# A change to a kernel

A Trainium2 kernel in raw Bass. Each change is traced through the code before it is run; then its result is given, and at the end why.

## The inputs

From the reference program:

~~~python
kernel_name = 'mk_gnn_preln_d1_gnn_r32_5bd920'
_drawn_inputs = setup_inputs
def setup_inputs(seed: int=0):
    np.random.seed(seed)
    _w = jnp.asarray
    def _rec_inputs():
        import jax
        import jax.numpy as jnp
        _gk = jax.random.key(seed)
        x = -0.0005121 + 1.001 * jax.random.normal(jax.random.fold_in(_gk, 1), (3125, 64), jnp.float32)
        _s = jax.random.randint(jax.random.fold_in(_gk, 2), (25000,), 0, 3125, jnp.int32)
        _d = jax.random.randint(jax.random.fold_in(_gk, 3), (25000,), 0, 3125, jnp.int32)
        _loop = jnp.arange(3125, dtype=jnp.int32)
        src = jnp.concatenate([_s, _d, _loop])
        dst = jnp.concatenate([_d, _s, _loop])
        _o = jnp.argsort(dst, stable=True)
        src = src[_o]
        dst = dst[_o]
        edge_attr_3 = 0.000669165 + 0.999965 * jax.random.normal(jax.random.fold_in(_gk, 11), (53125, 3), jnp.float32)
        return (x, src, dst, edge_attr_3)
    x, src, dst, edge_attr_3 = _rec_inputs()
    def _L0_gnn_setup():
        import jax, jax.numpy as jnp
        import numpy as np
        N_NODES = 50000
        N_EDGES = 25000
        IN_NF = 64
        HID_NF = 64
        OUT_NF = 64
        def _linear_init(key, fan_in, fan_out):
            kw, kb = jax.random.split(key)
            bound = 1.0 / np.sqrt(fan_in)
            W = jax.random.uniform(kw, (fan_in, fan_out), jnp.float32, -bound, bound)
            b = jax.random.uniform(kb, (fan_out,), jnp.float32, -bound, bound)
            return (W, b)
        key = jax.random.key(seed)
        ks = jax.random.split(key, 9)
        h = jax.random.normal(ks[0], (N_NODES, IN_NF), jnp.float32)
        edges_index = jax.random.randint(ks[1], (2, N_EDGES), 0, N_NODES, jnp.int64)
        coord_diff = jax.random.normal(ks[2], (N_EDGES, 3), jnp.float32)
        We1, be1 = _linear_init(ks[3], 2 * IN_NF + 1, HID_NF)
        We2, be2 = _linear_init(ks[4], HID_NF, HID_NF)
        Wa, ba = _linear_init(ks[5], HID_NF, 1)
        Wn1, bn1 = _linear_init(ks[6], HID_NF + IN_NF, HID_NF)
        Wn2, bn2 = _linear_init(ks[7], HID_NF, OUT_NF)
        return {'h': h, 'edges_index': edges_index, 'coord_diff': coord_diff, 'We1': We1, 'be1': be1, 'We2': We2, 'be2': be2, 'Wa': Wa, 'ba': ba, 'Wn1': Wn1, 'bn1': bn1, 'Wn2': Wn2, 'bn2': bn2}
    _L0_gnn_all = _L0_gnn_setup()
    _L0_gnn_in = {k: v for k, v in _L0_gnn_all.items() if k in ('We1', 'be1', 'We2', 'be2', 'Wa', 'ba', 'Wn1', 'bn1', 'Wn2', 'bn2')}
    del _L0_gnn_all
    return {'x': x, 'src': src, 'dst': dst, 'edge_attr_3': edge_attr_3, 'L0_gnn_We1': _L0_gnn_in['We1'], 'L0_gnn_be1': _L0_gnn_in['be1'], 'L0_gnn_We2': _L0_gnn_in['We2'], 'L0_gnn_be2': _L0_gnn_in['be2'], 'L0_gnn_Wa': _L0_gnn_in['Wa'], 'L0_gnn_ba': _L0_gnn_in['ba'], 'L0_gnn_Wn1': _L0_gnn_in['Wn1'], 'L0_gnn_bn1': _L0_gnn_in['bn1'], 'L0_gnn_Wn2': _L0_gnn_in['Wn2'], 'L0_gnn_bn2': _L0_gnn_in['bn2']}
def setup_inputs(seed=0):
    import zlib
    import numpy as np
    out = dict(_drawn_inputs(seed))
    spreads = {}
    factors = {'edge_attr_3': 200.0,
     'L0_gnn_be1': 200.0,
     'L0_gnn_Wa': 8.0,
     'L0_gnn_bn1': 3.535,
     'L0_gnn_be2': 47.144,
     'L0_gnn_We1': 8.0}
    for name, (base, spread) in spreads.items():
        noise = np.random.default_rng([zlib.crc32(name.encode()), seed]).standard_normal(out[name].shape)
        drawn = base * np.exp(spread * noise) if base else spread * noise
        out[name] = jnp.asarray(drawn.astype(out[name].dtype))
    for name, factor in factors.items():
        out[name] = (out[name] * factor).astype(out[name].dtype)
    return out
~~~

## The kernel

This version passes the check below. Parts that the changes do not touch are left out, as marked.

~~~python
import concourse.bass as bass
from concourse import mybir
from contextlib import ExitStack
import math
def graph_layer(nc, x, src, dst, edge_attr, We1, be1, We2, be2, Wa, ba, Wn1, bn1, Wn2, bn2, out):
    f32 = mybir.dt.float32
    i32 = mybir.dt.int32
    u32 = mybir.dt.uint32
    i16 = mybir.dt.int16
    bf16 = mybir.dt.bfloat16
    ALU = mybir.AluOpType
    ACT = mybir.ActivationFunctionType
    AX = mybir.AxisListType
    NODES, F = x.shape
    EDGES = src.shape[0]
    P = 128
    TILES = 4
    CH = TILES * P
    CHUNKS = -(-EDGES // CH)
    FULL = EDGES // CH
    REST = EDGES - FULL * CH
    SLOTS = 8
# ... lines 23 to 25 left out
    NP = 125
    NB = NODES // NP
    SPARE = 3136
    ROWS = SPARE + P
    ACCS = 2
    PER_ACC = TILES // ACCS
    EPS = 1e-5
    GROUP = 4
    GROUPS = [range(g, min(g + GROUP, NB)) for g in range(0, NB, GROUP)]
    PARTS = 3
    PF = PARTS * F
# ... lines 37 to 45 stand in the diff
    shares = [[(i, max(lo, i * NB) - i * NB, min(hi, (i + 1) * NB) - i * NB) for i in range(len(DENSE))
               if max(lo, i * NB) < min(hi, (i + 1) * NB)] for lo, hi in zip(cuts, cuts[1:])]
    SHARE = max(hi - lo for lo, hi in zip(cuts, cuts[1:]))
# ... lines 49 to 56 left out
    with ctx:
        def sb(name, shape, dt=f32):
            return ctx.enter_context(nc.sbuf_tensor(name, shape, dt))
        def pb(name, shape):
            return ctx.enter_context(nc.psum_tensor(name, shape, f32))
        def sem(name):
            return ctx.enter_context(nc.semaphore(name))
# ... lines 64 to 72 left out
        ident = sb("ident", [P, P])
# ... lines 74 to 77 left out
        limit = sb("limit", [P, 1])
        channel = sb("channel", [P, 1])
# ... lines 80 to 89 stand in the diff
        w_radial9 = sb("w_radial9", [PARTS * PARTS, F], bf16)
# ... lines 91 to 105 stand in the diff
        def part(columns, dt=f32):
            at = free[0]
            free[0] += columns
            v = arena[0:CHUNKS, at:at + columns]
# ... lines 110 to 120 left out
        half = SHARE * CH // 2
# ... lines 122 to 148 left out
        logit = [sb(f"logit{d}", [P, TILES]) for d in range(2)]
        att = [sb(f"att{d}", [P, TILES]) for d in range(2)]
# ... lines 151 to 174 stand in the diff
        dve_seq = sem("dve_seq")
        rows_made = sem("rows_made")
        rows_out = sem("rows_out")
        radial_out = sem("radial_out")
        cols_in_psum = sem("cols_in_psum")
        cols_taken = sem("cols_taken")
# ... lines 181 to 188 stand in the diff
        h_made = sem("h_made")
        hT_in_psum = sem("hT_in_psum")
        hT_taken = sem("hT_taken")
# ... lines 192 to 194 left out
        mid_made = sem("mid_made")
        parts_made = sem("parts_made")
# ... lines 197 to 237 left out
        scattered = [sem(f"scattered{k}") for k in range(ACCS)]
        aggs_in = [sem(f"aggs_in{k}") for k in range(2)]
# ... lines 240 to 242 left out
        aggT_taken = sem("aggT_taken")
# ... lines 244 to 246 left out
        y_made = sem("y_made")
        result_made = sem("result_made")
# ... lines 249 to 255 stand in the diff
            with engine.Fori(1, ROUNDS - 1) as n:
                for s in range(SLOTS):
# ... lines 258 to 267 stand in the diff
                                 parts[0:NP, own, :, :].rearrange("p b k f -> p b (k f)")).then_inc(done, 16)
        def ahead(n, s, steps):
# ... lines 270 to 276 left out
        def _(sp):
            sp.wait_ge(padded, 2)
            for flat, tile, done in ((dst, dst_i, edges_in), (src, src_i, edges_in)):
# ... lines 280 to 282 left out
                sp.dma_start(tile[FULL:CHUNKS, 0:REST],
                             flat[FULL * CH:EDGES].rearrange("(c e) -> c e", c=1)).then_inc(done, 16)
            sp.wait_ge(attr_padded, 1)
            v = edge_attr[0:FULL * CH, :].rearrange("(c e) k -> c e k", e=CH)
            sp.dma_start(attr[0:SPLIT, :, :], v[0:SPLIT, :, :]).then_inc(attr_in, 16)
# ... lines 288 to 293 stand in the diff
                             zeros_bf[0:F // 2, 0:(ROWS - NODES) * PF // (F // 2)]).then_inc(table_pads, 16)
            sp.wait_ge(rows_made, 2)
            sp.dma_start(dst_rows[:, :], dst_h[:, :]).then_inc(rows_out, 16)
# ... lines 297 to 303 stand in the diff
            def broadcast(rows, c, n):
                return rows[bass.ds(c, 1), :].to_broadcast([n, CH])
# ... lines 306 to 308 left out
            def load_window(c, s):
                first = sp.value_load(dst[bass.ds(c * CH, 1)].rearrange("(a b) -> a b", a=1),
                                      min_val=0, max_val=NODES - 1)
                sp.dma_start(window[s].rearrange("p k f -> p (k f)"),
                             b_table[bass.ds(first, WIN), :]).then_inc(win_in[s], 16)
# ... lines 314 to 326 left out
            for i in range(PARTS):
                sp.dma_start(w_radial9[PARTS * i:PARTS * (i + 1), :], w_radial_rows[:, :]).then_inc(w_rows_in, 16)
            store_tables(sp, 0, EARLY)
            store_radial()
            sp.wait_ge(radial_out, 16 * PARTS)
# ... lines 332 to 335 left out
            with sp.Fori(0, ROUNDS - 1) as n:
                for s in range(SLOTS):
                    c = n * SLOTS + s
                    for i, slot in enumerate(DENSE):
# ... lines 340 to 342 left out
                    sp.wait_ge(z1_made, c + 1)
# ... lines 344 to 359 stand in the diff
        def _(pool):
            nc.gpsimd.memset(ones[:, :], 1.0).then_inc(ones_made, 1)
            pool.wait_ge(ones_made, 1)
            nc.gpsimd.affine_select(out=ident[:, :], in_=ones[:, :], compare_op=ALU.is_equal, fill=0.0,
# ... lines 364 to 369 left out
            nc.gpsimd.tensor_copy(ident_bf[:, :], ident[:, :]).then_inc(consts, 1)
# ... lines 371 to 374 left out
            nc.gpsimd.tensor_tensor(attr2, attr, attr, ALU.mult).then_inc(squares_made, 1)
            pool.wait_ge(squares_made, 1)
            nc.gpsimd.tensor_tensor(radial, attr2[:, :, 0], attr2[:, :, 1], ALU.add).then_inc(squares_made, 1)
            pool.wait_ge(squares_made, 2)
            nc.gpsimd.tensor_tensor(radial, radial, attr2[:, :, 2], ALU.add).then_inc(radial_made, 1)
# ... lines 380 to 404 left out
            def step(n, s, before, after):
# ... lines 406 to 410 left out
                for j in range(TILES):
# ... lines 412 to 416 left out
                    if before or j >= ACCS:
                        pool.wait_ge(scattered[j % ACCS], after_scatters(c) + 16 * (j // ACCS))
                    met()
                    nc.gpsimd.indirect_dma_start(
# ... lines 421 to 423 left out
                        compute_op=ALU.add).then_inc(scattered[j % ACCS], 16)
# ... lines 425 to 428 left out
            pool.wait_ge(zeroed, 16 * ACCS)
            chunk_rounds(pool, step)
        @block.scalar
# ... lines 432 to 451 stand in the diff
            nc.scalar.activation(weight[:, :], weight[:, :], ACT.Exp).then_inc(weight_made, 1)
            act.wait_ge(std_made, 1)
            nc.scalar.activation(table_loaded[:, :], stat[:, 2, 0:1], ACT.Sigmoid)
            act.wait_ge(zeros_made, 1)
            for k in range(ACCS):
# ... lines 457 to 481 stand in the diff
                if g == 2:
                    act.wait_ge(radial_made, 1)
                    nc.scalar.copy(radial3[:, 0, :], radial).then_inc(radial_hi, 1)
                if g == 4:
                    act.wait_ge(radial_left, 1)
                    nc.scalar.copy(radial3[:, 1, :], attr2[:, :, 0]).then_inc(radial_mid, 1)
            mid(len(GROUPS) - 1)
            store_tables(act, EARLY, len(GROUPS))
            act.wait_ge(weights_in, LOADED_W)
            def dense_copy(n, i):
                act.wait_ge(dense_used, parts_until(n, DENSE[i]) + 1)
                for j in range(0, TILES, 2):
                    last = nc.scalar.copy(gath[DENSE[i]][:, j * PF:(j + 2) * PF], zt[j // 2][:, 0:2 * PF])
                last.then_inc(dense_copied, 1)
# ... lines 496 to 498 left out
            def sigmoid1(c, s):
                act.wait_ge(z1_made, c + 1)
                nc.scalar.activation(sig1[s % 2][:, :], z1[s % 2][0:F, :], ACT.Sigmoid,
                                     bias=be1_col[:, :]).then_inc(sig1_made, 1)
            sigmoid1(0, 0)
            def copy_sums(n, s, reused):
# ... lines 505 to 509 left out
                nc.scalar.copy(summed[s].rearrange("p t f -> p (t f)"), zs[s % 2][:, 0:TILES * (F + 1)]).then_inc(sum_copied, 1)
            def step(n, s, before, after):
# ... lines 512 to 516 left out
                nc.scalar.activation(sig2[d][:, :, :].rearrange("p t f -> p (t f)"), z2[d][:, 0:TILES * F],
                                     ACT.Sigmoid).then_inc(sig2_made, 1)
# ... lines 519 to 523 left out
                nc.scalar.activation(att[d][:, :], logit[d][:, :], ACT.Sigmoid,
                                     bias=ba_col[:, :]).then_inc(att_made, 1)
                act.wait_ge(att_made, c + 1)
                for j in range(TILES):
                    last = nc.scalar.mul(message[d][:, j, 0:F], e2[d][:, j, :], att[d][:, j:j + 1])
                last.then_inc(message_made, 1)
# ... lines 530 to 545 stand in the diff
            seq = [0]
            def link(ins):
                seq[0] += 1
                ins.then_inc(dve_seq, 1)
                dve.wait_ge(dve_seq, seq[0])
            nc.vector.memset(src_i[SPLIT:CHUNKS, :], NODES).then_inc(padded, 1)
# ... lines 552 to 557 stand in the diff
            nc.vector.tensor_scalar(weight[:, :], channel[:, :], -math.log(EDGE_BASE), (P // 2 - 1) * math.log(EDGE_BASE),
                                    ALU.mult, ALU.add).then_inc(weight_made, 1)
# ... lines 560 to 574 stand in the diff
            link(nc.vector.reciprocal(stat[:, 3, :], stat[:, 2, :]))
            link(nc.vector.tensor_tensor(stat[:, 4, :], stat[:, 3, :], stat[:, 3, :], ALU.mult))
            link(nc.vector.tensor_tensor(stat[:, 4, :], stat[:, 4, :], stat[:, 1, :], ALU.mult))
            link(nc.vector.tensor_scalar(stat[:, 4, :], stat[:, 4, :], -0.5, 1.5, ALU.mult, ALU.add))
            link(nc.vector.tensor_tensor(stat[:, 5, :], stat[:, 4, :], stat[:, 3, :], ALU.mult))
            for g, blocks in enumerate(GROUPS):
                own = slice(blocks[0], blocks[-1] + 1)
                nc.vector.scalar_tensor_tensor(
                    h[:, own, :], xc[:, own, :], 0.0,
                    stat[:, 5, own].rearrange("p (b a) -> p b a", a=1).to_broadcast([NP, len(blocks), F]),
                    ALU.max, ALU.mult).then_inc(h_made, 1)
# ... lines 586 to 602 left out
            def radial_stage(g):
                if g == 3:
                    dve.wait_ge(radial_hi, 1)
                    nc.vector.tensor_tensor(attr2[:, :, 0], radial, radial3[:, 0, :],
                                            ALU.subtract).then_inc(radial_left, 1)
                if g == 5:
                    dve.wait_ge(radial_mid, 1)
                    nc.vector.tensor_tensor(radial3[:, 2, :], attr2[:, :, 0], radial3[:, 1, :],
                                            ALU.subtract).then_inc(rows_made, 1)
# ... lines 612 to 615 left out
            def edge_columns():
                dve.wait_ge(spread_in_psum, 1)
                link(nc.vector.tensor_reduce(worst[:, :], z1[0][:, CHUNKS:2 * CHUNKS], axis=AX.X, op=ALU.max))
                link(nc.vector.tensor_scalar(fits[:, :], worst[:, :], (WIN - 1) / 2.0, None, ALU.is_le))
                nc.vector.tensor_copy(fits_i[0:1, 0:1], fits[0:1, 0:1]).then_inc(windows_known, 1)
                link(nc.vector.tensor_scalar(win_row[:, :], z1[0][:, 0:CHUNKS], channel[:, 0:1], 1.0, ALU.add, ALU.add))
                nc.vector.tensor_scalar(win_row[:, :], win_row[:, :], fits[:, 0:1], 1.0, ALU.mult,
                                        ALU.subtract).then_inc(windows_known, 1)
# ... lines 624 to 646 stand in the diff
                radial_stage(g)
            low(len(GROUPS) - 1)
            edge_columns()
            dve.wait_ge(weights_in, LOADED_W)
            dve.wait_ge(windows_known, 2)
            def dense_one_hots(n, w):
                at = 0
                for i, lo, hi in shares[w]:
                    if lo == 0:
                        dve.wait_ge(dense_in[i], 16 * (n + 1))
                    for b in range(lo, hi):
                        last = nc.vector.tensor_scalar(dense_onehot[w % 2][:, at, :], dense_src[i][:, :],
                                                       node_of[0:NP, b:b + 1], None, ALU.is_equal)
                        at += 1
                last.then_inc(dense_made, 1)
# ... lines 662 to 701 left out
            def step(n, s, before, after):
# ... lines 703 to 705 left out
                for j in range(TILES):
                    last = nc.vector.tensor_scalar(same[d][:, j, :], src_bc[s][:, j * P:(j + 1) * P],
# ... lines 708 to 712 left out
                nc.vector.tensor_tensor(e2[d][:, :, :].rearrange("p t f -> p (t f)"), z2[d][:, 0:TILES * F],
                                        sig2[d][:, :, :].rearrange("p t f -> p (t f)"), ALU.mult).then_inc(e2_made, 1)
                dve.wait_ge(e2_made, c + 1)
                nc.vector.tensor_tensor(ewa[d][:, :, :], e2[d][:, :, :],
                                        wa[:, :].rearrange("p (t f) -> p t f", t=1).to_broadcast([P, TILES, F]),
                                        ALU.mult).then_inc(ewa_made, 1)
# ... lines 719 to 721 left out
                nc.vector.tensor_reduce(logit[d][:, :], ewa[d][:, :, :], axis=AX.X, op=ALU.add).then_inc(logit_made, 1)
# ... lines 723 to 729 left out
            chunk_rounds(dve, step)
            scatter_rows(ROUNDS - 1, SLOTS - 1)
# ... lines 732 to 759 stand in the diff
                pe.wait_ge(diag_made, 1)
# ... lines 761 to 769 stand in the diff
            def h_transposed(g):
# ... lines 771 to 782 stand in the diff
                pe.wait_ge(hT_taken, g + 1)
# ... lines 784 to 796 stand in the diff
                if part == len(shares[w]):
                    return
                i, lo, hi = shares[w][part]
                at = sum(end - start for _, start, end in shares[w][:part])
# ... lines 801 to 808 left out
                for b in range(lo, hi):
                    for j in range(TILES):
                        last = nc.tensor.matmul(zt[j // 2][:, j % 2 * PF:(j % 2 + 1) * PF],
# ... lines 812 to 814 left out
                last.then_inc(dense_used, 1)
# ... lines 816 to 819 left out
            def first_layer(n, s):
# ... lines 821 to 838 left out
                for j in range(TILES):
                    for k in range(PARTS):
                        last = picked(s, gath[s], j, k)
                last.then_inc(z1_made, 1)
# ... lines 843 to 848 stand in the diff
                c = n * SLOTS + s
# ... lines 850 to 852 left out
                for j in range(TILES):
                    last = nc.tensor.matmul(zs[d][:, j * (F + 1):(j + 1) * (F + 1)], same[d][:, j, :],
                                            message[d][:, j, :], start=True, stop=True)
                last.then_inc(sum_made, 1)
            def step(n, s, before, after):
# ... lines 858 to 860 left out
                for j in range(TILES):
                    last = nc.tensor.matmul(z2[d][:, j * F:(j + 1) * F], e1[d][:, j * P:(j + 1) * P], we2[:, :],
                                            start=True, stop=True)
                last.then_inc(z2_made, 1)
# ... lines 865 to 872 left out
            chunk_rounds(pe, step)
# ... lines 874 to 905 stand in the diff
    import numpy as _np
# ... lines 907 to 919 left out
~~~

## The check

Each version is built for the chip and then run in the instruction-level simulator with its race detector on. The run must end, and the outputs must be finite and agree with the reference within bounds. A version can fail by a data race, a semaphore race, a deadlock, NaN or inf, wrong values, a read of memory that it has not written, or a refusal by the build. The simulator fills memory that was never written with NaN and refuses most reads of bytes that still belong to an earlier tile.

## Change 1, to the kernel above

~~~diff
--- before.py
+++ after.py
@@ -37,9 +37,11 @@
     DENSE = [2, 5, 7]
     DENSE_LEAD = 2
     EDGE_BASE = 3.0
+    PAIRS = -(-NB // 2)
+    NODE_PAIRS = [range(q, min(q + 4, PAIRS)) for q in range(0, PAIRS, 4)]
     EARLY = 4
-    X_HALVES = [slice(0, NB // 2), slice(NB // 2, NB)]
     SPLIT = 96
+    FINAL_HALVES = [slice(0, 16), slice(16, NB)]
     assert NP * NB == NODES and ROUNDS * SLOTS == CHUNKS and CHUNKS <= P and FULL == CHUNKS - 1
     assert NODES + WIN <= ROWS and NODES < SPARE and (ROWS * F) % P == 0
     cuts = [len(DENSE) * NB * w // SLOTS for w in range(SLOTS + 1)]
@@ -80,10 +82,10 @@
         node_of = sb("node_of", [P, NB])
         zeros = sb("zeros", [P, ROWS * F // P])
         zeros_bf = zeros.bitcast(bf16)
-        we1ab = sb("we1ab", [F, 2 * F])
+        we1ab = sb("we1ab", [2 * F, 2 * F])
         we2 = sb("we2", [F + 1, F])
-        wn1 = sb("wn1", [2 * F, F])
-        wn2 = sb("wn2", [F, F])
+        wn1 = sb("wn1", [2 * F, 2, 2 * F])
+        wn2 = sb("wn2", [2 * F, 2 * F])
         bn2_all = sb("bn2_all", [NP, F])
         w_radial = sb("w_radial", [1, 2, F])
         w_radial3 = sb("w_radial3", [1, PARTS, F], bf16)
@@ -91,15 +93,14 @@
         wa = sb("wa", [P, F])
         ba_col = sb("ba_col", [P, 1])
         be1_col = sb("be1_col", [F, 1])
-        bn1_col = sb("bn1_col", [F, 1])
+        bn1_col = sb("bn1_col", [2 * F, 1])
         xs = sb("xs", [NP, NB, F])
         xc = sb("xc", [NP, NB, F])
-        h = sb("h", [NP, NB, F])
+        h = sb("h", [NP, 2 * PAIRS, F])
         stat = sb("stat", [NP, 6, NB])
-        nodesT = sb("nodesT", [2 * F, NB * NP])
-        hT = nodesT[0:F, :]
-        a_parts = sb("a_parts", [P, NB, PARTS, F], bf16)
-        b_parts = sb("b_parts", [P, NB, PARTS, F], bf16)
+        hT = sb("hT", [2 * F, PAIRS * NP])
+        ab_parts = sb("ab_parts", [P, 2, NB, PARTS, F], bf16)
+        a_parts, b_parts = ab_parts[:, 0], ab_parts[:, 1]
         ab_left = [sb(f"ab_left{g}", [NP, GROUP, 2, F]) for g in range(2)]
         arena = sb("arena", [P, 5888])
         free = [0]
@@ -151,24 +152,28 @@
         same = [sb(f"same{d}", [P, TILES, P]) for d in range(2)]
         message = [sb(f"message{d}", [P, TILES, F + 1]) for d in range(2)]
         shift = [sb(f"shift{d}", [P, TILES]) for d in range(2)]
-        aggs = [v[0:NP, :, :, :].rearrange("p b k f -> p (b k f)").bitcast(f32)[:, 0:NB * F]
+        aggs = [v[0:NP, :, :, :].rearrange("p b k f -> p (b k f)").bitcast(f32)[:, 0:2 * PAIRS * F]
                 .rearrange("p (b f) -> p b f", f=F) for v in (a_parts, b_parts)]
-        sig3 = arena[0:F, 0:NB * NP]
-        final = sb("final", [P, NB * NP])
-        n1 = final[0:F, :]
+        aggT = sb("aggT", [2 * F, PAIRS * NP])
+        sig3 = arena[:, 0:PAIRS * NP]
+        final = sb("final", [P, SLOTS * TILES * PF // 2])
+        n1 = final[:, 0:PAIRS * NP]
         gath_b = [final[:, s * TILES * PF // 2:(s + 1) * TILES * PF // 2].bitcast(bf16) for s in range(SLOTS)]
         result = xc
         z1 = [pb(f"z1_{d}", [P, 512]) for d in range(2)]
         z2 = [pb(f"z2_{d}", [P, 512]) for d in range(2)]
         zs = [pb(f"zs_{d}", [P, 512]) for d in range(2)]
         zt = [pb(f"zt_{d}", [P, 512]) for d in range(2)]
-        NODE_BANKS = [*z1, *z2, *zs, *zt]
+        NODE_BANKS = [*z1, *z2]
+        Y_BANKS = [*zs, *zt]
         padded = sem("padded")
         attr_padded = sem("attr_padded")
         ones_made = sem("ones_made")
         zeros_made = sem("zeros_made")
         edges_in = sem("edges_in")
         attr_in = sem("attr_in")
+        weights_zeroed = sem("weights_zeroed")
+        we1_in = sem("we1_in")
         weights_in = sem("weights_in")
         x_in = sem("x_in")
         consts = sem("consts")
@@ -181,8 +186,6 @@
         diag_made = sem("diag_made")
         spread_in_psum = sem("spread_in_psum")
         windows_known = sem("windows_known")
-        xc_made = sem("xc_made")
-        squares_in_h = sem("squares_in_h")
         floats_made = sem("floats_made")
         var_made = sem("var_made")
         std_made = sem("std_made")
@@ -249,7 +252,7 @@
         result_out = sem("result_out")
         def after_scatters(c):
             return 16 * PER_ACC * c
-        LOADED_W = 16 * 11
+        LOADED_W = 16 * 14
         def chunk_rounds(engine, step):
             for s in range(SLOTS):
                 step(0, s, s, SLOTS)
@@ -258,10 +261,17 @@
                     step(n, s, SLOTS, SLOTS)
             for s in range(SLOTS):
                 step(ROUNDS - 1, s, SLOTS, SLOTS - 1 - s)
-        def ab_psum(g):
-            return zt[g % 2][0:NP, 0:len(GROUPS[g]) * 2 * F].rearrange("p (b t f) -> p b t f", t=2, f=F)
+        def ab_of_blocks(g, odd):
+            count = len(GROUPS[g][odd::2])
+            return ([zt, z2][odd][g % 2][0:NP, 0:count * 2 * F].rearrange("p (b t f) -> p b t f", t=2, f=F),
+                    ab_left[g % 2][:, odd:len(GROUPS[g]):2, :, :])
+        def part_of_blocks(g, k, odd=0, step=1):
+            first, end = GROUPS[g][0] + odd, GROUPS[g][-1] + 1
+            return ab_parts[0:NP, :, first:end:step, k, :].rearrange("p t b f -> p b t f")
+        def pairs(g):
+            return range(GROUPS[g][0] // 2, GROUPS[g][-1] // 2 + 1)
         def store_tables(engine, first, end):
-            engine.wait_ge(parts_made, 2 * end)
+            engine.wait_ge(parts_made, end)
             own = slice(GROUPS[first][0], GROUPS[end - 1][-1] + 1)
             for table, parts, done in ((a_table, a_parts, a_out), (b_table, b_parts, b_out)):
                 engine.dma_start(table[0:NODES, :].rearrange("(p b) f -> p b f", b=NB)[:, own, :],
@@ -288,6 +298,19 @@
             sp.dma_start(attr[SPLIT:FULL, :, :], v[SPLIT:FULL, :, :]).then_inc(attr_in, 16)
             sp.dma_start(attr[FULL:CHUNKS, 0:REST, :],
                          edge_attr[FULL * CH:EDGES, :].rearrange("(c e) k -> c e k", c=1)).then_inc(attr_in, 16)
+            sp.wait_ge(weights_zeroed, 2)
+            sp.dma_start(we2[0:F, :], We2[:, :]).then_inc(weights_in, 16)
+            sp.dma_start(we2[F:F + 1, :], be2.rearrange("(a f) -> a f", a=1)).then_inc(weights_in, 16)
+            for k in range(2):
+                own = slice(k * F, (k + 1) * F)
+                for half in range(2):
+                    sp.dma_start(wn1[own, half, own], Wn1[half * F:(half + 1) * F, :]).then_inc(weights_in, 16)
+                sp.dma_start(wn2[own, own], Wn2[:, :]).then_inc(weights_in, 16)
+                sp.dma_start(bn1_col[own, :], bn1.rearrange("(f a) -> f a", a=1)).then_inc(weights_in, 16)
+            sp.dma_start(bn2_all[:, :], bn2.rearrange("(a f) -> a f", a=1).to_broadcast([NP, F])).then_inc(weights_in, 16)
+            sp.dma_start(wa[:, :], Wa.rearrange("f a -> a f").to_broadcast([P, F])).then_inc(weights_in, 16)
+            sp.dma_start(ba_col[:, :], ba.rearrange("(a f) -> a f", a=1).to_broadcast([P, 1])).then_inc(weights_in, 16)
+            sp.dma_start(be1_col[:, :], be1.rearrange("(f a) -> f a", a=1)).then_inc(weights_in, 16)
             sp.wait_ge(zeros_made, 1)
             for table in (a_table, b_table):
                 sp.dma_start(table[NODES:ROWS, :].rearrange("r f -> (r f)").rearrange("(p q) -> p q", p=F // 2),
@@ -297,7 +320,7 @@
             sp.dma_start(src_rows[:, :], src_h[:, :]).then_inc(rows_out, 16)
             def store_radial():
                 sp.wait_ge(rows_made, 3)
-                sp.wait_ge(parts_made, 2 * len(GROUPS))
+                sp.wait_ge(parts_made, len(GROUPS))
                 v = radial_rows.rearrange("c (i j) e -> c i j e", j=PARTS)
                 for j in range(PARTS):
                     sp.dma_start(v[:, :, j, :], radial3[:, :, :]).then_inc(radial_out, 16)
@@ -344,16 +367,13 @@
                     sp.wait_ge(same_made, c + 1)
                     load_rows(c + SLOTS, s)
                     load_window(c + SLOTS, s)
-            halves = [(0, EARLY), (EARLY, len(GROUPS))]
-            for half, (first, end) in enumerate(halves):
-                own = slice(GROUPS[first][0], GROUPS[end - 1][-1] + 1)
+            for half, own in enumerate(FINAL_HALVES):
                 for k in range(ACCS):
                     sp.wait_ge(scattered[k], after_scatters(CHUNKS))
                     sp.dma_start(aggs[k][:, own, :], acc[k][0:NODES, :].rearrange("(p b) f -> p b f", b=NB)[:, own, :]
                                  ).then_inc(aggs_in[half], 16)
-            for first, end in halves:
-                own = slice(GROUPS[first][0], GROUPS[end - 1][-1] + 1)
-                sp.wait_ge(result_made, end)
+            for half, own in enumerate(FINAL_HALVES):
+                sp.wait_ge(result_made, [2, len(NODE_PAIRS)][half])
                 sp.dma_start(out.rearrange("(p b) f -> p b f", b=NB)[:, own, :], result[:, own, :]).then_inc(result_out, 16)
             sp.wait_ge(result_out, 32)
         @block.gpsimd
@@ -432,20 +452,9 @@
         def _(act):
             act.dma_start(xs[:, :, :], x.rearrange("(p b) f -> p b f", b=NB)).then_inc(x_in, 16)
             act.dma_start(w_radial[:, 0, :], We1[2 * F:2 * F + 1, :]).then_inc(w_row_in, 16)
-            act.dma_start(we1ab[:, 0:F], We1[0:F, :]).then_inc(weights_in, 16)
-            act.dma_start(we1ab[:, F:2 * F], We1[F:2 * F, :]).then_inc(weights_in, 16)
-            act.dma_start(we2[0:F, :], We2[:, :]).then_inc(weights_in, 16)
-            act.dma_start(we2[F:F + 1, :], be2.rearrange("(a f) -> a f", a=1)).then_inc(weights_in, 16)
-            act.dma_start(wn1[:, :], Wn1[:, :]).then_inc(weights_in, 16)
-            act.dma_start(wn2[:, :], Wn2[:, :]).then_inc(weights_in, 16)
-            act.dma_start(bn2_all[:, :], bn2.rearrange("(a f) -> a f", a=1).to_broadcast([NP, F])).then_inc(weights_in, 16)
-            act.dma_start(wa[:, :], Wa.rearrange("f a -> a f").to_broadcast([P, F])).then_inc(weights_in, 16)
-            act.dma_start(ba_col[:, :], ba.rearrange("(a f) -> a f", a=1).to_broadcast([P, 1])).then_inc(weights_in, 16)
-            act.dma_start(be1_col[:, :], be1.rearrange("(f a) -> f a", a=1)).then_inc(weights_in, 16)
-            act.dma_start(bn1_col[:, :], bn1.rearrange("(f a) -> f a", a=1)).then_inc(weights_in, 16)
-            for k, own in enumerate(X_HALVES):
-                act.wait_ge(xc_made, k + 1)
-                nc.scalar.activation(h[:, own, :], xc[:, own, :], ACT.Square).then_inc(squares_in_h, 1)
+            for k in range(2):
+                act.dma_start(we1ab[k * F:(k + 1) * F, 0:F], We1[0:F, :]).then_inc(we1_in, 16)
+                act.dma_start(we1ab[k * F:(k + 1) * F, F:2 * F], We1[F:2 * F, :]).then_inc(we1_in, 16)
             act.wait_ge(var_made, 1)
             nc.scalar.activation(stat[:, 2, :], stat[:, 1, :], ACT.Sqrt).then_inc(std_made, 1)
             act.wait_ge(weight_made, 1)
@@ -457,25 +466,19 @@
                 act.dma_start(acc[k].rearrange("r f -> (r f)").rearrange("(p q) -> p q", p=P),
                               zeros[:, :]).then_inc(zeroed, 16)
             def take_hT(g):
-                blocks = GROUPS[g]
-                w = len(blocks) * NP
+                o, w = pairs(g)[0] * NP, len(pairs(g)) * NP
                 act.wait_ge(hT_in_psum, g + 1)
-                nc.scalar.copy(hT[:, blocks[0] * NP:blocks[0] * NP + w], zs[g % 2][0:F, 0:w]).then_inc(hT_taken, 1)
+                nc.scalar.copy(hT[:, o:o + w], zs[g % 2][:, 0:w]).then_inc(hT_taken, 1)
             def mid(g):
-                blocks = GROUPS[g]
                 act.wait_ge(left_made, g + 1)
-                for t, parts in enumerate((a_parts, b_parts)):
-                    last = nc.scalar.copy(parts[0:NP, blocks[0]:blocks[-1] + 1, 1, :],
-                                          ab_left[g % 2][:, 0:len(blocks), t, :])
-                last.then_inc(mid_made, 1)
+                nc.scalar.copy(part_of_blocks(g, 1), ab_left[g % 2][:, 0:len(GROUPS[g]), :, :]).then_inc(mid_made, 1)
             take_hT(0)
             for g, blocks in enumerate(GROUPS):
                 if g + 1 < len(GROUPS):
                     take_hT(g + 1)
                 act.wait_ge(ab_in_psum, g + 1)
-                v = ab_psum(g)
-                for t, parts in enumerate((a_parts, b_parts)):
-                    last = nc.scalar.copy(parts[0:NP, blocks[0]:blocks[-1] + 1, 0, :], v[:, :, t, :])
+                for odd in range(min(2, len(blocks))):
+                    last = nc.scalar.copy(part_of_blocks(g, 0, odd, 2), ab_of_blocks(g, odd)[0])
                 last.then_inc(hi_made, 1)
                 if g:
                     mid(g - 1)
@@ -530,16 +533,16 @@
             chunk_rounds(act, step)
             copy_sums(ROUNDS - 1, SLOTS - 1, True)
             def take_aggT(g):
-                o, w = GROUPS[g][0] * NP, len(GROUPS[g]) * NP
+                o, w = NODE_PAIRS[g][0] * NP, len(NODE_PAIRS[g]) * NP
                 act.wait_ge(aggT_in_psum, g + 1)
-                nc.scalar.copy(nodesT[F:2 * F, o:o + w], NODE_BANKS[g][F:2 * F, 0:w]).then_inc(aggT_taken, 1)
+                nc.scalar.copy(aggT[:, o:o + w], Y_BANKS[g][:, 0:w]).then_inc(aggT_taken, 1)
             take_aggT(0)
-            for g, blocks in enumerate(GROUPS):
-                o, w = blocks[0] * NP, len(blocks) * NP
-                if g + 1 < len(GROUPS):
+            for g, own in enumerate(NODE_PAIRS):
+                o, w = own[0] * NP, len(own) * NP
+                if g + 1 < len(NODE_PAIRS):
                     take_aggT(g + 1)
                 act.wait_ge(z3_made, g + 1)
-                nc.scalar.activation(sig3[:, o:o + w], NODE_BANKS[g][0:F, 0:w], ACT.Sigmoid,
+                nc.scalar.activation(sig3[:, o:o + w], NODE_BANKS[g][:, 0:w], ACT.Sigmoid,
                                      bias=bn1_col[:, :]).then_inc(sig3_made, 1)
         @block.vector
         def _(dve):
@@ -552,6 +555,9 @@
             nc.vector.memset(dst_i[SPLIT:CHUNKS, :], NODES).then_inc(padded, 1)
             nc.vector.memset(attr[SPLIT:CHUNKS, :, :], 0.0).then_inc(attr_padded, 1)
             nc.vector.memset(zeros[:, :], 0.0).then_inc(zeros_made, 1)
+            nc.vector.memset(wn1[:, :, :], 0.0).then_inc(weights_zeroed, 1)
+            nc.vector.memset(wn2[:, :], 0.0).then_inc(weights_zeroed, 1)
+            nc.vector.memset(h[:, NB:2 * PAIRS, :], 0.0)
             for d in range(2):
                 nc.vector.memset(e1[d][F:F + 1, :], 1.0)
             dve.wait_ge(consts, 4)
@@ -560,15 +566,11 @@
             dve.wait_ge(x_in, 16)
             link(nc.vector.tensor_reduce(stat[:, 0, :], xs[:, :, :], axis=AX.X, op=ALU.add))
             link(nc.vector.tensor_scalar(stat[:, 0, :], stat[:, 0, :], 1.0 / F, None, ALU.mult))
-            for own in X_HALVES:
-                n_own = own.stop - own.start
-                nc.vector.tensor_tensor(xc[:, own, :], xs[:, own, :],
-                                        stat[:, 0, own].rearrange("p (b a) -> p b a", a=1).to_broadcast([NP, n_own, F]),
-                                        ALU.subtract).then_inc(xc_made, 1)
-            for k, own in enumerate(X_HALVES):
-                dve.wait_ge(squares_in_h, k + 1)
-                last = nc.vector.tensor_reduce(stat[:, 3, own], h[:, own, :], axis=AX.X, op=ALU.add)
-            link(last)
+            link(nc.vector.tensor_tensor(xc[:, :, :], xs[:, :, :],
+                                         stat[:, 0, :].rearrange("p (b a) -> p b a", a=1).to_broadcast([NP, NB, F]),
+                                         ALU.subtract))
+            link(nc.vector.tensor_tensor(h[:, 0:NB, :], xc[:, :, :], xc[:, :, :], ALU.mult))
+            link(nc.vector.tensor_reduce(stat[:, 3, :], h[:, 0:NB, :], axis=AX.X, op=ALU.add))
             nc.vector.tensor_scalar(stat[:, 1, :], stat[:, 3, :], 1.0 / F, EPS, ALU.mult, ALU.add).then_inc(var_made, 1)
             dve.wait_ge(var_made, 1)
             dve.wait_ge(std_made, 1)
@@ -624,23 +626,20 @@
                 for t, cols in enumerate((src_cols, dst_cols)):
                     dve.wait_ge(cols_in_psum, t + 1)
                     link(nc.vector.tensor_copy(cols[:, :, :].rearrange("p c t -> p t c"),
-                                               z2[t][:, 0:TILES * CHUNKS].rearrange("p (t c) -> p t c", t=TILES)))
+                                               [z1[1], zs[0]][t][:, 0:TILES * CHUNKS].rearrange("p (t c) -> p t c", t=TILES)))
                 for c in range(2):
                     gather_indices(c, c)
             def low(g):
-                blocks = GROUPS[g]
                 dve.wait_ge(mid_made, g + 1)
-                for t, parts in enumerate((a_parts, b_parts)):
-                    own = parts[0:NP, blocks[0]:blocks[-1] + 1, :, :]
-                    nc.vector.tensor_tensor(own[:, :, 2, :], ab_left[g % 2][:, 0:len(blocks), t, :], own[:, :, 1, :],
-                                            ALU.subtract).then_inc(parts_made, 1)
+                nc.vector.tensor_tensor(part_of_blocks(g, 2), ab_left[g % 2][:, 0:len(GROUPS[g]), :, :],
+                                        part_of_blocks(g, 1), ALU.subtract).then_inc(parts_made, 1)
             for g, blocks in enumerate(GROUPS):
                 dve.wait_ge(hi_made, g + 1)
                 if g >= 2:
-                    dve.wait_ge(parts_made, 2 * (g - 1))
-                for t, parts in enumerate((a_parts, b_parts)):
-                    last = nc.vector.tensor_tensor(ab_left[g % 2][:, 0:len(blocks), t, :], ab_psum(g)[:, :, t, :],
-                                                   parts[0:NP, blocks[0]:blocks[-1] + 1, 0, :], ALU.subtract)
+                    dve.wait_ge(parts_made, g - 1)
+                for odd in range(min(2, len(blocks))):
+                    in_psum, left = ab_of_blocks(g, odd)
+                    last = nc.vector.tensor_tensor(left, in_psum, part_of_blocks(g, 0, odd, 2), ALU.subtract)
                 last.then_inc(left_made, 1)
                 if g:
                     low(g - 1)
@@ -732,28 +731,30 @@
             nc.vector.tensor_tensor(xs[:, :, :], xs[:, :, :],
                                     bn2_all[:, :].rearrange("p (b f) -> p b f", b=1).to_broadcast([NP, NB, F]),
                                     ALU.add).then_inc(x_made, 1)
+            nc.vector.memset(aggs[0][:, NB:2 * PAIRS, :], 0.0)
             dve.wait_ge(x_made, 1)
-            for g, blocks in enumerate(GROUPS):
-                own = slice(blocks[0], blocks[-1] + 1)
-                dve.wait_ge(aggs_in[g // EARLY], 16 * ACCS)
+            for g, own in enumerate(NODE_PAIRS):
+                own = slice(2 * own[0], min(2 * own[-1] + 2, NB))
+                dve.wait_ge(aggs_in[g // 2], 16 * ACCS)
                 nc.vector.tensor_tensor(aggs[0][:, own, :], aggs[0][:, own, :], aggs[1][:, own, :],
                                         ALU.add).then_inc(agg_made, 1)
             def silu3(g):
-                o, w = GROUPS[g][0] * NP, len(GROUPS[g]) * NP
+                o, w = NODE_PAIRS[g][0] * NP, len(NODE_PAIRS[g]) * NP
                 dve.wait_ge(sig3_made, g + 1)
-                nc.vector.scalar_tensor_tensor(n1[:, o:o + w], NODE_BANKS[g][0:F, 0:w], bn1_col[:, 0:1],
+                nc.vector.scalar_tensor_tensor(n1[:, o:o + w], NODE_BANKS[g][:, 0:w], bn1_col[:, 0:1],
                                                sig3[:, o:o + w], ALU.add, ALU.mult).then_inc(n1_made, 1)
             def add_x(g):
-                own = slice(GROUPS[g][0], GROUPS[g][-1] + 1)
+                own = slice(2 * NODE_PAIRS[g][0], min(2 * NODE_PAIRS[g][-1] + 2, NB))
+                n_own = own.stop - own.start
                 dve.wait_ge(y_made, g + 1)
                 nc.vector.tensor_tensor(result[:, own, :],
-                                        NODE_BANKS[g][0:NP, 0:len(GROUPS[g]) * F].rearrange("p (b f) -> p b f", f=F),
+                                        Y_BANKS[g][0:NP, 0:n_own * F].rearrange("p (b f) -> p b f", f=F),
                                         xs[:, own, :], ALU.add).then_inc(result_made, 1)
-            for g in range(len(GROUPS)):
+            for g in range(len(NODE_PAIRS)):
                 silu3(g)
                 if g:
                     add_x(g - 1)
-            add_x(len(GROUPS) - 1)
+            add_x(len(NODE_PAIRS) - 1)
         @block.tensor
         def _(pe):
             def edge_columns():
@@ -761,9 +762,10 @@
                 nc.tensor.matmul(z1[0][:, 0:2 * CHUNKS], ones[0:CHUNKS, :],
                                  diag[:, :, :].rearrange("p a c -> p (a c)"), start=True, stop=True).then_inc(spread_in_psum, 1)
                 pe.wait_ge(floats_made, 2)
+                pe.wait_ge(hT_taken, len(GROUPS))
                 for t, rows in enumerate((src_f, dst_f)):
                     for j in range(TILES):
-                        last = nc.tensor.matmul(z2[t][:, j * CHUNKS:(j + 1) * CHUNKS], rows[:, j * P:(j + 1) * P],
+                        last = nc.tensor.matmul([z1[1], zs[0]][t][:, j * CHUNKS:(j + 1) * CHUNKS], rows[:, j * P:(j + 1) * P],
                                                 ident[0:CHUNKS, 0:CHUNKS], start=True, stop=True)
                     last.then_inc(cols_in_psum, 1)
             pe.wait_ge(consts, 4)
@@ -771,12 +773,13 @@
                 pe.wait_ge(h_made, g + 1)
                 if g >= 2:
                     pe.wait_ge(hT_taken, g - 1)
-                for i, b in enumerate(GROUPS[g]):
-                    last = nc.tensor.matmul(zs[g % 2][0:F, i * NP:(i + 1) * NP], h[:, b, :], ident[0:NP, 0:NP],
-                                            start=True, stop=True)
+                for i, q in enumerate(pairs(g)):
+                    last = nc.tensor.matmul(zs[g % 2][:, i * NP:(i + 1) * NP],
+                                            h[:, 2 * q:2 * q + 2, :].rearrange("p b f -> p (b f)"),
+                                            ident[0:NP, 0:NP], start=True, stop=True)
                 last.then_inc(hT_in_psum, 1)
             h_transposed(0)
-            pe.wait_ge(weights_in, LOADED_W)
+            pe.wait_ge(we1_in, 64)
             for g, blocks in enumerate(GROUPS):
                 if g + 1 < len(GROUPS):
                     h_transposed(g + 1)
@@ -784,13 +787,13 @@
                 if g >= 2:
                     pe.wait_ge(left_made, g - 1)
                 for i, b in enumerate(blocks):
-                    last = nc.tensor.matmul(zt[g % 2][0:NP, i * 2 * F:(i + 1) * 2 * F],
-                                            hT[:, b * NP:(b + 1) * NP], we1ab[:, :], start=True, stop=True)
+                    last = nc.tensor.matmul([zt, z2][i % 2][g % 2][0:NP, i // 2 * 2 * F:(i // 2 + 1) * 2 * F],
+                                            hT[b % 2 * F:(b % 2 + 1) * F, b // 2 * NP:(b // 2 + 1) * NP],
+                                            we1ab[b % 2 * F:(b % 2 + 1) * F, :], start=True, stop=True)
                 last.then_inc(ab_in_psum, 1)
-                if g == 3:
-                    edge_columns()
+            edge_columns()
             pe.wait_ge(windows_known, 2)
-            pe.wait_ge(parts_made, 2 * len(GROUPS))
+            pe.wait_ge(parts_made, len(GROUPS))
             pe.wait_ge(w_rows_in, 16 * PARTS)
             all_fit = pe.value_load(fits_i[0:1, 0:1], min_val=0, max_val=1)
             def dense_products(n, w, part, opening=False):
@@ -843,6 +846,7 @@
             for w in range(DENSE_LEAD):
                 for part in range(2):
                     dense_products(0, w, part, opening=True)
+            pe.wait_ge(weights_in, LOADED_W)
             first_layer(0, 0)
             first_layer(0, 1)
             def sum_by_src(n, s):
@@ -874,32 +878,33 @@
             sum_by_src(ROUNDS - 1, SLOTS - 1)
             def agg_transposed(g):
                 pe.wait_ge(agg_made, g + 1)
-                for i, b in enumerate(GROUPS[g]):
-                    last = nc.tensor.matmul(NODE_BANKS[g][F:2 * F, i * NP:(i + 1) * NP], aggs[0][:, b, :],
+                for i, q in enumerate(NODE_PAIRS[g]):
+                    last = nc.tensor.matmul(Y_BANKS[g][:, i * NP:(i + 1) * NP],
+                                            aggs[0][:, 2 * q:2 * q + 2, :].rearrange("p b f -> p (b f)"),
                                             ident[0:NP, 0:NP], start=True, stop=True)
                 last.then_inc(aggT_in_psum, 1)
             def second_product(g):
                 pe.wait_ge(n1_made, g + 1)
-                for i, b in enumerate(GROUPS[g]):
-                    last = nc.tensor.matmul(NODE_BANKS[g][0:NP, i * F:(i + 1) * F], n1[:, b * NP:(b + 1) * NP],
+                for i, q in enumerate(NODE_PAIRS[g]):
+                    last = nc.tensor.matmul(Y_BANKS[g][0:NP, i * 2 * F:(i + 1) * 2 * F], n1[:, q * NP:(q + 1) * NP],
                                             wn2[:, :], start=True, stop=True)
                 last.then_inc(y_made, 1)
             pe.wait_ge(sum_copied, CHUNKS)
             pe.wait_ge(scattered[ACCS - 1], after_scatters(CHUNKS - 1))
-            for g, blocks in enumerate(GROUPS):
-                o, w = blocks[0] * NP, len(blocks) * NP
-                nc.tensor.matmul(NODE_BANKS[g][0:F, 0:w], wn1[0:F, :], nodesT[0:F, o:o + w], start=True, stop=False)
+            for g, own in enumerate(NODE_PAIRS):
+                o, w = own[0] * NP, len(own) * NP
+                nc.tensor.matmul(NODE_BANKS[g][:, 0:w], wn1[:, 0, :], hT[:, o:o + w], start=True, stop=False)
             agg_transposed(0)
-            for g, blocks in enumerate(GROUPS):
-                o, w = blocks[0] * NP, len(blocks) * NP
-                if g + 1 < len(GROUPS):
+            for g, own in enumerate(NODE_PAIRS):
+                o, w = own[0] * NP, len(own) * NP
+                if g + 1 < len(NODE_PAIRS):
                     agg_transposed(g + 1)
                 pe.wait_ge(aggT_taken, g + 1)
-                nc.tensor.matmul(NODE_BANKS[g][0:F, 0:w], wn1[F:2 * F, :], nodesT[F:2 * F, o:o + w], start=False,
+                nc.tensor.matmul(NODE_BANKS[g][:, 0:w], wn1[:, 1, :], aggT[:, o:o + w], start=False,
                                  stop=True).then_inc(z3_made, 1)
                 if g:
                     second_product(g - 1)
-            second_product(len(GROUPS) - 1)
+            second_product(len(NODE_PAIRS) - 1)
 _INS = ['x', 'src', 'dst', 'edge_attr_3', 'L0_gnn_We1', 'L0_gnn_be1', 'L0_gnn_We2', 'L0_gnn_be2', 'L0_gnn_Wa',
         'L0_gnn_ba', 'L0_gnn_Wn1', 'L0_gnn_bn1', 'L0_gnn_Wn2', 'L0_gnn_bn2']
 def kernel(**inputs):
~~~

### Trace

1. Inventory, in diff order.
   - Constants: `PAIRS` = 13 and `NODE_PAIRS` = 0-3, 4-7, 8-11, 12. `FINAL_HALVES` = 0:16 and 16:25; `X_HALVES` goes.
   - Tiles: `we1ab` is stacked twice, `wn1` and `wn2` become block-diagonal, and `h` grows to 26 blocks. `hT` and `aggT` replace `nodesT`. `ab_parts` holds both part tables.
   - Views: `aggs`, `sig3`, `final`, `n1`, `NODE_BANKS`, `Y_BANKS`.
   - Semaphores: `weights_zeroed` and `we1_in` in, `xc_made` and `squares_in_h` out, `LOADED_W` = 224.
   - Helpers, then SP: weight DMAs other than those of `We1` move to SP, `parts_made` thresholds are halved, final loads and stores are resliced.
   - ACT: the weight DMAs other than those of `We1`, and Square, go; `take_hT`, `mid`, hi copies and the tail change.
   - DVE: three memsets, variance done locally, `edge_columns` banks, residuals, tail.
   - PE: `edge_columns` banks and place, paired transposes, AB products over four banks, late `weights_in` wait, paired tail.

2. Weights. Does the count reach 224? SP issues two for `we2`, four for each of two `k` (two `wn1`, one `wn2`, one `bn1_col`), then four more: 14 × 16 = 224. The removed list was 11, matching the old constant, so no hidden DMA adds to it. `we1_in` gets 4 × 16 = 64, which PE awaits. The memsets of `wn1` and `wn2` each increment `weights_zeroed`, and SP waits for 2 before overwriting the diagonal blocks. DVE reaches those memsets with no wait in the printed lines between, so SP is not stuck.

3. Who still needs the weights early? The AB loop needs only `we1ab`. `we2` is first read in PE's `step`, after `pe.wait_ge(weights_in, LOADED_W)`. ACT and DVE keep their own waits before their loops.

4. Normalization. `xc`, the squares in `h[:, 0:NB, :]` and the reduction are each wrapped in `link`, which waits for completion. The final `h` writes come after further links, so no stale read replaces the removed handshakes. `h[:, 25, :]` is zeroed by an earlier DVE instruction; PE reads it in group 6 after `h_made` 7. The Trainium skill (the PSUM page) calls the VectorE queue strict FIFO, and five linked instructions whose completion is awaited lie between.

5. Paired transpose. For g=0, pairs 0 and 1: the stationary operand is `h[:, 0:2]` as [125,128] and the output [128,125] lands in zs[0] columns 0:125, then 125:250. Even blocks occupy rows 0:64, odd blocks 64:128. g=6 gives pair 12 with a zero odd half. Reusing zs at g=2 waits for `hT_taken` 1, the copy of g=0. The copies fill `hT` 0:250 and so on up to 1500:1625.

6. AB products. Block 1 uses hT rows 64:128 and `we1ab` rows 64:128: same start partition. Its output goes to z2, while block 0 goes to zt. Could two row tiles collide in a bank? Groups start at multiples of 4, so `i % 2 == b % 2`, and the row tiles have separate banks. Columns are 0:128 and 128:256. At g=2, `left_made` 1 covers both residuals of g=0; DVE had waited for `hi_made`, which comes after both ACT copies in FIFO order. Group 6 has one block, and `min(2, len(blocks))` skips the unwritten z2.

7. Parts views. For g=0, odd=1 the slice 1:4:2 selects blocks 1 and 3; PSUM has [125,2,2,64], `ab_left[:, 1:4:2]` the same. Too many dimensions for `tensor_tensor`? The Trainium skill's DVE operand page gives it three 3-D patterns; partitions are separate from those steps, and here there are three free dimensions (b, t, f). It fits, though this is the least proven form.

8. `parts_made` now rises once per group. At g=2 DVE waits for 1 before reusing ab_left[0], which is low(0), itself after mid(0). Stores wait for 4 and 7, `store_radial` and PE for 7: all attainable. No printed reader retains the factor 2; hidden lines cannot be checked.

9. `edge_columns` now writes z1[1] and zs[0]. Is zs[0] still being read by ACT? `pe.wait_ge(hT_taken, 7)` closes it, and ACT reaches take_hT(6) without needing edge columns. DVE asks for `spread_in_psum` only after low(6), and PE has by then no wait on DVE's edge work before issuing it. No cycle. Widths are 4 × 104 = 416.

10. After that, z1[1] is rewritten by first_layer(0, 1). `windows_known` 2 fires before DVE copies z1[1], so it does not protect the copy. What does? Both copies are linked, and DVE issues `dense_one_hots` only after `edge_columns` and so increments `dense_made` later. PE's opening dense products consume those one-hots before first_layer. Their wait line lies in 801-808, unprinted and untouched, but the same data needs it. zs[0] is rewritten later still. The z2 readers of the AB phase are covered by `parts_made` 7.

11. Tail inputs. `aggs[0]` spans 1664 floats of the 2400 in a_parts; the b view starts at 4800 bf16, an even offset. The memset hits floats 1600:1664 while the DMAs fill 0:1600, so they are disjoint. Could PE still read a_parts for dense products? DVE's last `e2` needs z2 of chunk 103, and PE issues that after every dense product, finishing matmuls in order. Stores of a_parts precede the gathers through `a_out` in unprinted lines.

12. Final loads: groups 0 and 1 cover blocks 0:16 and use aggs_in[0]; groups 2 and 3 cover 16:25 and use aggs_in[1], each at 32. Result stores wait for 2 and 4 additions, matching.

13. Tail PSUM. z3 for g takes 500 columns (125 for g=3) in z1/z2, with `start=True`; the second product has `start=False` in the same bank, and nothing else is written there between. aggT goes to zs/zt, whose last ACT reader is behind `sum_copied` 104 and the earlier dense copies. second_product(g) overwrites that bank only after `n1_made`, hence after `z3_made` and `aggT_taken`. Its width 4 × 128 = 512 fills one bank. Pair columns are blocks 2q and 2q+1, as `add_x` reads them: 512 columns, or 64 for g=3.

14. Values. The diagonal blocks give Wn1 top on h and bottom on agg; the off-diagonal zeros keep blocks apart, and the pad is finite. `bn1_col` is filled on both halves. `n1` needs 1625 of 3072 columns; gath_b's last slot ends at 3072. sig3 and n1 now reach rows 64:128 of old loop data, but follow `z3_made`, which depends on all scatters. SBUF growth is about 1.5 KiB per partition, whose total cannot be formed.

15. Weighing: no fault is found. The riskiest access is PE's rewrite of z1[1] against DVE's column copy, closed by `link` plus the later `dense_made`; next are the 3-D operands of the residuals. A pass is forecast, with the remainder in hidden lines and build legality.

Verdict before the run: it passes the check (chance of passing: 84 in 100).

### Result

The version passed the check.

## Why change 1 passed

A near version failed with a data race:

~~~text
PsumBankConflict: PSUM bank conflict (core 0): PE WRITE(zt_0) and the earlier PE WRITE(zt_0) both use PSUM bank 6, partitions 0-31, and nothing orders them: the earlier instruction is PE instruction #5 and engine PE is only synchronized with PE instructions through #2. PSUM collision: two Tensor Engine matmuls from different row tiles (stationary operands at SBUF partitions 0 and 64, tiling mode 64x128) write the same PSUM bank quadrant (partitions 0-124 and 0-124) without ordering. The PE array runs different row tiles of one tiling mode concurrently; on trn2 this is NRT error 1004 (PSUM_COLLISION) at 4 or more fp32 columns per matmul and silently wrong sums at 1-2 columns.
[cut]
~~~

From that version to this one (the hunks that bear on the fault; 3 others are left out):

~~~diff
--- before.py
+++ after.py
@@ -262,10 +262,15 @@
             for s in range(SLOTS):
                 step(ROUNDS - 1, s, SLOTS, SLOTS - 1 - s)
-        def ab_psum(g):
-            return zt[g % 2][0:NP, 0:len(GROUPS[g]) * 2 * F].rearrange("p (b t f) -> p b t f", t=2, f=F)
+        def ab_of_blocks(g, odd):
+            count = len(GROUPS[g][odd::2])
+            return ([zt, z2][odd][g % 2][0:NP, 0:count * 2 * F].rearrange("p (b t f) -> p b t f", t=2, f=F),
+                    ab_left[g % 2][:, odd:len(GROUPS[g]):2, :, :])
+        def part_of_blocks(g, k, odd=0, step=1):
+            first, end = GROUPS[g][0] + odd, GROUPS[g][-1] + 1
+            return ab_parts[0:NP, :, first:end:step, k, :].rearrange("p t b f -> p b t f")
         def pairs(g):
             return range(GROUPS[g][0] // 2, GROUPS[g][-1] // 2 + 1)
         def store_tables(engine, first, end):
-            engine.wait_ge(parts_made, 2 * end)
+            engine.wait_ge(parts_made, end)
             own = slice(GROUPS[first][0], GROUPS[end - 1][-1] + 1)
             for table, parts, done in ((a_table, a_parts, a_out), (b_table, b_parts, b_out)):
@@ -477,7 +478,6 @@
                     take_hT(g + 1)
                 act.wait_ge(ab_in_psum, g + 1)
-                v = ab_psum(g)
-                for t, parts in enumerate((a_parts, b_parts)):
-                    last = nc.scalar.copy(parts[0:NP, blocks[0]:blocks[-1] + 1, 0, :], v[:, :, t, :])
+                for odd in range(min(2, len(blocks))):
+                    last = nc.scalar.copy(part_of_blocks(g, 0, odd, 2), ab_of_blocks(g, odd)[0])
                 last.then_inc(hi_made, 1)
                 if g:
@@ -627,21 +627,18 @@
                     dve.wait_ge(cols_in_psum, t + 1)
                     link(nc.vector.tensor_copy(cols[:, :, :].rearrange("p c t -> p t c"),
-                                               z2[t][:, 0:TILES * CHUNKS].rearrange("p (t c) -> p t c", t=TILES)))
+                                               [z1[1], zs[0]][t][:, 0:TILES * CHUNKS].rearrange("p (t c) -> p t c", t=TILES)))
                 for c in range(2):
                     gather_indices(c, c)
             def low(g):
-                blocks = GROUPS[g]
                 dve.wait_ge(mid_made, g + 1)
-                for t, parts in enumerate((a_parts, b_parts)):
-                    own = parts[0:NP, blocks[0]:blocks[-1] + 1, :, :]
-                    nc.vector.tensor_tensor(own[:, :, 2, :], ab_left[g % 2][:, 0:len(blocks), t, :], own[:, :, 1, :],
-                                            ALU.subtract).then_inc(parts_made, 1)
+                nc.vector.tensor_tensor(part_of_blocks(g, 2), ab_left[g % 2][:, 0:len(GROUPS[g]), :, :],
+                                        part_of_blocks(g, 1), ALU.subtract).then_inc(parts_made, 1)
             for g, blocks in enumerate(GROUPS):
                 dve.wait_ge(hi_made, g + 1)
                 if g >= 2:
-                    dve.wait_ge(parts_made, 2 * (g - 1))
-                for t, parts in enumerate((a_parts, b_parts)):
-                    last = nc.vector.tensor_tensor(ab_left[g % 2][:, 0:len(blocks), t, :], ab_psum(g)[:, :, t, :],
-                                                   parts[0:NP, blocks[0]:blocks[-1] + 1, 0, :], ALU.subtract)
+                    dve.wait_ge(parts_made, g - 1)
+                for odd in range(min(2, len(blocks))):
+                    in_psum, left = ab_of_blocks(g, odd)
+                    last = nc.vector.tensor_tensor(left, in_psum, part_of_blocks(g, 0, odd, 2), ALU.subtract)
                 last.then_inc(left_made, 1)
                 if g:
@@ -766,7 +763,8 @@
                                  diag[:, :, :].rearrange("p a c -> p (a c)"), start=True, stop=True).then_inc(spread_in_psum, 1)
                 pe.wait_ge(floats_made, 2)
+                pe.wait_ge(hT_taken, len(GROUPS))
                 for t, rows in enumerate((src_f, dst_f)):
                     for j in range(TILES):
-                        last = nc.tensor.matmul(z2[t][:, j * CHUNKS:(j + 1) * CHUNKS], rows[:, j * P:(j + 1) * P],
+                        last = nc.tensor.matmul([z1[1], zs[0]][t][:, j * CHUNKS:(j + 1) * CHUNKS], rows[:, j * P:(j + 1) * P],
                                                 ident[0:CHUNKS, 0:CHUNKS], start=True, stop=True)
                     last.then_inc(cols_in_psum, 1)
@@ -790,12 +788,11 @@
                     pe.wait_ge(left_made, g - 1)
                 for i, b in enumerate(blocks):
-                    last = nc.tensor.matmul(zt[g % 2][0:NP, i * 2 * F:(i + 1) * 2 * F],
+                    last = nc.tensor.matmul([zt, z2][i % 2][g % 2][0:NP, i // 2 * 2 * F:(i // 2 + 1) * 2 * F],
                                             hT[b % 2 * F:(b % 2 + 1) * F, b // 2 * NP:(b // 2 + 1) * NP],
                                             we1ab[b % 2 * F:(b % 2 + 1) * F, :], start=True, stop=True)
                 last.then_inc(ab_in_psum, 1)
-                if g == 3:
-                    edge_columns()
+            edge_columns()
             pe.wait_ge(windows_known, 2)
-            pe.wait_ge(parts_made, 2 * len(GROUPS))
+            pe.wait_ge(parts_made, len(GROUPS))
             pe.wait_ge(w_rows_in, 16 * PARTS)
             all_fit = pe.value_load(fits_i[0:1, 0:1], min_val=0, max_val=1)
~~~

The riskiest place is the AB product loop. `hT` now stacks even blocks on rows 0:64 and odd blocks on rows 64:128, so neighbouring matmuls use different row tiles. The line that keeps them apart is `[zt, z2][i % 2][g % 2][0:NP, ...]`. Groups start at multiples of 4, so `i % 2 == b % 2`: row tile 0 writes only `zt`, row tile 64 only `z2`.

The near version had the same operands but wrote every block to `zt[g % 2]`. Its message names two PE writes of `zt_0` in bank 6, from stationary partitions 0 and 64, mode 64x128, unordered (PE #5, synchronized only through #2). Disjoint columns do not help. The rule stands in the message and on the Trainium skill's PSUM page, which quotes AWS's tiling guide: two TensorE writes from different row tiles of one tiling mode into one bank and quadrant must be ordered by software. In-order matmul issue was not enough.

Using `z2` as the odd bank also forced other lines. The column transposes move to `[z1[1], zs[0]][t]` behind `pe.wait_ge(hT_taken, len(GROUPS))`, and the residuals read through `ab_of_blocks`. Reuse two groups later is held by `pe.wait_ge(left_made, g - 1)`. What would happen with the old `z2` transposes kept is not run.

On a chip. No chip run of this version is shown, and a pass in the simulator leaves that open.

The trace in hindsight. The forecast was right. Step 6 decided it: it asked whether two row tiles share a bank and closed it with `i % 2 == b % 2`, exactly the near version's fault. Step 4 is false in "five linked instructions whose completion is awaited lie between": five `link` calls stand before `var_made` and five more, from `reciprocal` to `stat[:, 5, :]`, before `h_made`, so at least ten; its conclusion stands. Step 10 rests on the left-out wait of `dense_products`, step 11 partly on left-out `a_out` waits, and step 9 on unprinted increments of `diag_made` and `floats_made`. The result settles, for the simulator, the operand forms doubted in step 7, the reuse of `z1[1]`, and the space total.

To carry over. When a change stacks matmul operands on partitions 0 and 64 so that neighbouring matmuls fall in different row tiles of one tiling mode, check that each row tile writes its own PSUM bank or bank quadrant, or is ordered by a wait or an explicit drain, even when the columns are disjoint. Then recheck every other user of the bank taken for the second tile.
